# A change to a kernel

A Trainium2 kernel in Tile. Each change is traced through the code before it is run; then its result is given, and at the end why.

## The inputs

From the reference program:

~~~python
kernel_name = 'mk_sandwich_d2_jaxref_r8_d8c273'
~~~

The reference program's inputs, by name, type and shape:

~~~text
L0_attn_x: float32 [4, 1024, 128]
L0_attn_time_decay: float32 [128]
L0_attn_time_first: float32 [128]
L0_attn_time_shift: float32 [1, 1, 128]
L0_attn_Wk: float32 [128, 128]
L0_attn_Wv: float32 [128, 128]
L0_attn_Wr: float32 [128, 128]
L0_attn_Wck: float32 [512, 128]
L0_attn_Wcv: float32 [128, 512]
L0_attn_Wcr: float32 [128, 128]
L0_attn_ln1_w: float32 [128]
L0_attn_ln1_b: float32 [128]
L0_attn_ln2_w: float32 [128]
L0_attn_ln2_b: float32 [128]
L0_ffn_w_gate: float32 [16, 128]
L0_ffn_w1_e: float32 [16, 64, 128]
L0_ffn_w3_e: float32 [16, 64, 128]
L0_ffn_w2_e: float32 [16, 128, 64]
L0_ffn_w1_s: float32 [128, 128]
L0_ffn_w3_s: float32 [128, 128]
L0_ffn_w2_s: float32 [128, 128]
L1_attn_Wq: float32 [128, 128]
L1_attn_Wk: float32 [128, 128]
L1_attn_Wv: float32 [128, 128]
L1_attn_Wbeta: float32 [128, 32]
L1_attn_bbeta: float32 [32]
L1_attn_Wo: float32 [128, 128]
L1_attn_bo: float32 [128]
L1_attn_ln_gamma: float32 [128]
L1_attn_ln_beta: float32 [128]
L1_ffn_attn_norm_w: float32 [128]
L1_ffn_ffn_norm_w: float32 [128]
L1_ffn_wq: float32 [128, 128]
L1_ffn_wk: float32 [32, 128]
L1_ffn_wv: float32 [32, 128]
L1_ffn_wo: float32 [128, 128]
L1_ffn_gate_w: float32 [8, 128]
L1_ffn_expert_w: float32 [8, 128, 128]
~~~

## The kernel

This version passes the check below. Parts that the changes do not touch are left out, as marked.

~~~python
from collections import deque
from contextlib import ExitStack
import numpy as np
import concourse.bass as bass
import concourse.tile as tile
from concourse import mybir
from concourse.masks import make_causal_mask, make_identity
from concourse._compat import with_exitstack
FP = mybir.dt.float32
BF = mybir.dt.bfloat16
AF = mybir.ActivationFunctionType
ALU = mybir.AluOpType
AX = mybir.AxisListType
PSUM = bass.MemoryType.PSUM
P = 128
NB = 4
T = 1024
CH = 512
NH = T // CH
NBLK = T // P
MASKED = -1.0e30
VECS = [
    "time_first", "time_shift", "ln1_w", "ln1_b", "ln2_w", "ln2_b", "bo", "ln_gamma",
    "ln_beta", "attn_norm_w", "ffn_norm_w", "bbeta0", "bbeta1",
]
VI = {n: i for i, n in enumerate(VECS)}
def r3(ap, a):
    return ap.rearrange("p (a b) -> p a b", a=a)
@with_exitstack
def sandwich(ctx: ExitStack, tc: tile.TileContext, x, vecs, cmats, rope, wa, wb, wc, wd, out):
    nc = tc.nc
    const = ctx.enter_context(tc.tile_pool(name="const", bufs=1))
    dram = ctx.enter_context(tc.tile_pool(name="dram", bufs=2, space=bass.MemoryType.DRAM))
    for_a, for_b = ExitStack(), ExitStack()
    pa = for_a.enter_context(tc.tile_pool(name="pa", bufs=1, side="left"))
    pb = for_b.enter_context(tc.tile_pool(name="pb", bufs=1, side="right"))
    nc.scalar.preload_act_table_set("natural_log_exp_and_others")
    cm = const.tile([P, 3 * P + 64], FP, name="cm")
    nc.sync.dma_start(out=cm, in_=cmats)
    center, mean, selden = (cm[:, i * P : (i + 1) * P] for i in range(3))
    into = r3(cm[:, 3 * P :], 2)
    vt = const.tile([P, len(VECS)], FP, name="vt")
    nc.sync.dma_start(out=vt, in_=vecs)
    def vec(name):
        i = VI[name]
        return vt[:, i : i + 1]
    xT = [const.tile([P, T], FP, name=f"xT{b}") for b in range(NB)]
    means = const.tile([P, NB, NBLK], FP, name="means")
    xtok = {}
    def load_x(b, h):
        xt = pa.tile([P, 4, P], FP, tag="xtok", name="xtok", bufs=2)
        nc.sync.dma_start(out=xt, in_=x[b, h * CH : (h + 1) * CH, :].rearrange("(n p) c -> p n c", p=P))
        xtok[b, h] = xt
    load_x(0, 0)
    wat = pa.tile([P, 12, P], FP, name="wat", bufs=1)
    nc.sync.dma_start(out=wat, in_=wa.rearrange("p (a b) -> p a b", a=12))
    load_x(0, 1)
    wbt = pb.tile([P, 3 * 1024 + 3 * 128 + 16], FP, name="wbt")
    nc.sync.dma_start(out=wbt, in_=wb)
    wct = const.tile([P, 4 * P + 32], FP, name="wct", bufs=1)
    nc.sync.dma_start(out=wct, in_=wc)
    ident = const.tile([P, P], FP, name="ident")
    make_identity(nc, ident)
    def filled(val, name):
        t = const.tile([P, 1], FP, name=name)
        nc.gpsimd.memset(t, val)
        return t
    one = filled(1.0, "one")
    eps5 = filled(1e-5, "eps5")
    eps6 = filled(1e-6, "eps6")
    eps10 = filled(1e-10, "eps10")
    eps11 = filled(1e-11, "eps11")
    class Room:
        def __init__(self, pool, stage, bufs, sbuf=None, own=""):
            self.pool, self.stage, self.bufs, self.sbuf, self.own = pool, stage, bufs, sbuf, own
        def __call__(self, shape, name, dt=FP):
            return self.pool.tile(shape, dt, tag="mm" + self.stage, name=name, bufs=self.bufs)
        def scratch(self, tag, shape=(P, CH), bufs=2):
            return self.sbuf.tile(list(shape), FP, tag=tag + self.own, name=tag, bufs=bufs)
    def chunk(h):
        return slice(h * CH, (h + 1) * CH)
    def rstd(var, eps, scale=1.0, to=None):
        r = var if to is None else to
        nc.scalar.activation(r, var, AF.Ln, bias=eps, scale=scale)
        nc.scalar.activation(r, r, AF.Exp, scale=-0.5)
        return r
    def mean_square(pp, src, bias=0.0):
        sq = pp.scratch("rs")
        nc.scalar.activation(sq, src, AF.Square, bias=bias)
        return project(pp, mean, sq, "ln_v")
    def sigmoid(dst, src, plus=0.0):
        nc.vector.tensor_scalar(dst, src, plus, -41.0, ALU.add, ALU.max)
        nc.scalar.activation(dst, dst, AF.Exp, scale=-1.0)
        nc.scalar.activation(dst, dst, AF.Ln, bias=one)
        nc.scalar.activation(dst, dst, AF.Exp, scale=-1.0)
    def project(pp, lhsT, rhs, name):
        ps = pp([P, CH], name)
        nc.tensor.matmul(ps, lhsT=lhsT, rhs=rhs, start=True, stop=True)
        return ps
    def topk(vals, nb, n_e, k, restart, pool):
        v8 = pool.tile([P, nb, 8], FP, name="v8")
        for n in range(nb):
            nc.vector.max(out=v8[:, n, :], in_=vals[:, n, :])
        shape = [P, nb, n_e]
        thr = v8[:, :, k - 1 : k].to_broadcast(shape)
        sel = pool.tile(shape, FP, name="sel")
        nc.vector.tensor_tensor(sel, vals, thr, op=ALU.is_gt)
        eq = pool.tile(shape, FP, name="eq")
        nc.vector.tensor_tensor(eq, vals, thr, op=ALU.is_equal)
        left = pool.tile([P, nb, 1], FP, name="left")
        nc.vector.tensor_reduce(left, sel, AX.X, ALU.add)
        nc.vector.tensor_scalar(left, left, -1.0, float(k), ALU.mult, ALU.add)
        nth = pool.tile(shape, FP, name="nth")
        flat = "p n e -> p (n e)"
        nc.vector.tensor_tensor_scan(
            nth.rearrange(flat), restart.rearrange(flat), eq.rearrange(flat), 0.0,
            op0=ALU.mult, op1=ALU.add,
        )
        nc.vector.tensor_tensor(nth, nth, left.to_broadcast(shape), op=ALU.is_le)
        nc.vector.tensor_mul(eq, eq, nth)
        nc.vector.tensor_add(sel, sel, eq)
        return sel
    def restarts(nb, n_e, pool, name):
        t = pool.tile([P, nb, n_e], FP, name=name, bufs=1)
        nc.gpsimd.memset(t, 1.0)
        nc.gpsimd.memset(t[:, :, 0:1], 0.0)
        return t
    def normalized(w, nb, n_e, plus, pool):
        s = pool.tile([P, nb, 1], FP, name="wsum")
        nc.vector.tensor_reduce(s, w, AX.X, ALU.add)
        if plus:
            nc.vector.tensor_scalar_add(s, s, plus)
        nc.vector.reciprocal(s, s)
        nc.vector.tensor_mul(w, w, s.to_broadcast([P, nb, n_e]))
    nfirst = const.tile([P, 1], FP, name="nfirst")
    nc.gpsimd.tensor_scalar_mul(nfirst, vec("time_first"), -1.0)
    def stage_a(b, pp):
        own = pp.own
        ts = vec("time_shift")
        def buf(tag, shape=(P, CH), bufs=1):
            return pa.tile(list(shape), FP, tag=tag + own, name=tag, bufs=bufs)
        x1 = buf("x1", (P, T))
        h2 = buf("h2", (P, T + 1))
        carry = buf("carry", (P, 4), 2)
        nc.gpsimd.tensor_copy(carry[:, 0:1], ts)
        nc.gpsimd.memset(carry[:, 1:2], 0.0)
        nc.gpsimd.memset(carry[:, 2:3], 1.0)
        nc.gpsimd.memset(carry[:, 3:4], 0.0)
        def chained(tag, which):
            t = buf(tag, (P, CH + 1))
            nc.gpsimd.tensor_copy(t[:, 0:1], carry[:, which : which + 1])
            return t
        def keep(t, which, h):
            if h + 1 < NH:
                nc.gpsimd.tensor_copy(carry[:, which : which + 1], t[:, CH : CH + 1])
        def sigmoid_steps(dst, src, plus=0.0):
            nc.vector.tensor_scalar(dst, src, plus, -41.0, ALU.add, ALU.max)
            yield
            nc.scalar.activation(dst, dst, AF.Exp, scale=-1.0)
            nc.scalar.activation(dst, dst, AF.Ln, bias=one)
            nc.scalar.activation(dst, dst, AF.Exp, scale=-1.0)
            yield
        for h in range(NH):
            c = chunk(h)
            if (b, h) not in xtok:
                load_x(b, h)
            xt = xtok[b, h]
            at = means[:, b, h * 4 : h * 4 + 4]
            nc.vector.tensor_reduce(at, xt, AX.X, ALU.add)
            nc.vector.tensor_scalar_mul(at, at, 1.0 / P)
            nc.gpsimd.tensor_sub(xt, xt, at.unsqueeze(2).to_broadcast([P, 4, P]))
            yield
            pt = pp([P, CH], "x_t")
            for j in range(4):
                nc.tensor.transpose(pt[:, j * P : (j + 1) * P], xt[:, j, :], ident)
            nc.scalar.copy(xT[b][:, c], pt)
            yield
            var = mean_square(pp, xT[b][:, c])
            yield
            rs = rstd(var, eps5, to=pp.scratch("rs"))
            both = rstd(var, eps10, scale=1.0 + 1e-5)
            yield
            nc.gpsimd.tensor_mul(x1[:, c], xT[b][:, c], rs)
            hs = chained("hs", 0)
            nc.vector.scalar_tensor_tensor(
                hs[:, 1:], xT[b][:, c], vec("ln1_w"), both, op0=ALU.mult, op1=ALU.mult
            )
            nc.vector.tensor_scalar_add(hs[:, 1:], hs[:, 1:], vec("ln1_b"))
            keep(hs, 0, h)
            yield
            xxx = buf("xxx")
            nc.gpsimd.tensor_sub(xxx, hs[:, 1:], hs[:, :CH])
            nc.vector.scalar_tensor_tensor(xxx, xxx, ts, hs[:, 1:], op0=ALU.mult, op1=ALU.add)
            yield
            k, v, r = buf("k"), buf("v"), buf("r")
            nc.scalar.copy(k, project(pp, wat[:, 0, :], xxx, "k_ps"))
            nc.vector.tensor_copy(v, project(pp, wat[:, 1, :], xxx, "v_ps"))
            yield
            later_r = sigmoid_steps(r, project(pp, wat[:, 2, :], xxx, "r_ps"))
            mx = chained("mx", 1)
            nc.vector.tensor_tensor_scan(mx[:, 1:], k, k, mx[:, 0:1], op0=ALU.max, op1=ALU.max)
            keep(mx, 1, h)
            yield
            next(later_r)
            d = buf("d")
            nc.gpsimd.tensor_sub(d, mx[:, :CH], mx[:, 1:])
            nc.scalar.activation(d, d, AF.Exp)
            ss = chained("ss", 2)
            nc.gpsimd.tensor_sub(ss[:, 1:], k, mx[:, 1:])
            nc.scalar.activation(ss[:, 1:], ss[:, 1:], AF.Exp)
            yield
            nc.vector.tensor_tensor_scan(ss[:, 1:], d, ss[:, 1:], ss[:, 0:1], op0=ALU.mult, op1=ALU.add)
            keep(ss, 2, h)
            yield from later_r
            nc.scalar.activation(d, ss[:, :CH], AF.Ln)
            yield
            nc.vector.tensor_add(d, d, mx[:, :CH])
            nc.vector.tensor_sub(d, d, k)
            yield
            e1, e2 = mx[:, :CH], k
            nc.vector.tensor_scalar_min(e1, d, 0.0)
            nc.scalar.activation(e1, e1, AF.Exp)
            nc.vector.tensor_scalar_max(e2, d, 0.0)
            nc.scalar.activation(e2, e2, AF.Exp, scale=-1.0)
            yield
            nc.vector.tensor_mul(e2, e2, v)
            aa = chained("aa", 3)
            nc.vector.tensor_tensor_scan(aa[:, 1:], e1, e2, aa[:, 0:1], op0=ALU.mult, op1=ALU.add)
            keep(aa, 3, h)
            yield
            yield from sigmoid_steps(d, d, nfirst)
            o = xxx
            nc.gpsimd.tensor_sub(o, aa[:, :CH], v)
            nc.vector.tensor_mul(o, o, d)
            yield
            nc.gpsimd.tensor_add(o, o, v)
            nc.vector.tensor_mul(o, o, r)
            yield
            nc.gpsimd.tensor_add(x1[:, c], x1[:, c], o)
            yield
            pc_ = project(pp, center, x1[:, c], "ln_c")
            var = mean_square(pp, pc_)
            yield
            rs = rstd(var, eps5, to=pp.scratch("rs"))
            yield
            now = h2[:, 1 + h * CH : 1 + (h + 1) * CH]
            nc.vector.scalar_tensor_tensor(now, pc_, vec("ln2_w"), rs, op0=ALU.mult, op1=ALU.mult)
            nc.vector.tensor_scalar_add(now, now, vec("ln2_b"))
            yield
        nc.gpsimd.tensor_copy(h2[:, 0:1], h2[:, T : T + 1])
        for h in range(NH):
            c = chunk(h)
            now = h2[:, 1 + h * CH : 1 + (h + 1) * CH]
            xx2 = buf("xxx")
            nc.gpsimd.tensor_sub(xx2, h2[:, c], now)
            nc.vector.scalar_tensor_tensor(xx2, xx2, ts, now, op0=ALU.mult, op1=ALU.add)
            yield
            rc = buf("r")
            later_r = sigmoid_steps(rc, project(pp, wat[:, 11, :], xx2, "rc_ps"))
            next(later_r)
            kcs = []
            for j in range(4):
                kc = pa.tile([P, CH], FP, tag="kc", name="kc", bufs=4)
                nc.scalar.activation(kc, project(pp, wat[:, 3 + j, :], xx2, "kc_ps"), AF.Relu)
                nc.scalar.activation(kc, kc, AF.Square)
                kcs.append(kc)
            pv = pp([P, CH], "vv_ps")
            for j in range(4):
                nc.tensor.matmul(pv, lhsT=wat[:, 7 + j, :], rhs=kcs[j], start=(j == 0), stop=(j == 3))
            yield
            yield from later_r
            nc.vector.tensor_mul(rc, pv, rc)
            nc.gpsimd.tensor_add(rc, rc, x1[:, c])
            yield
            pc_ = project(pp, center, rc, "ln_c")
            var = mean_square(pp, pc_)
            yield
            rs = rstd(var, eps5, to=pp.scratch("rs"))
            yield
            nc.vector.tensor_mul(rc, pc_, rs)
            nc.gpsimd.tensor_add(xT[b][:, c], xT[b][:, c], rc)
            yield
    tri = pb.tile([P, 4, 4], FP, name="tri")
# ... lines 284 to 292 left out
    def centered(w3d, n, pool, name):
        m = pool.tile([P, n, 1], FP, name=name, bufs=1)
        nc.vector.tensor_reduce(m, w3d, AX.X, ALU.add)
        nc.vector.tensor_scalar_mul(m, m, 1.0 / P)
        nc.gpsimd.tensor_sub(w3d, w3d, m.to_broadcast([P, n, P]))
    centered(w2, 8, pb, "w2mean")
    centered(w2s.unsqueeze(1), 1, pb, "w2smean")
    ready_b = {}
    def gates_b(b, pp):
        n1 = []
        ready_b[b] = n1, dram.tile([16, 8, T], FP, tag="rows", name="rows")
        for h in range(NH):
            var = mean_square(pp, xT[b][:, chunk(h)])
            yield
            rs = rstd(var, eps5)
            n1.append(pb.tile([P, CH], FP, tag="n1", name="n1", bufs=3))
            nc.vector.tensor_mul(n1[h], xT[b][:, chunk(h)], rs)
            yield
        pg = pp([P, NBLK, 16], "gate_ps")
        for n in range(NBLK):
            nc.tensor.matmul(
                pg[:, n, :], lhsT=n1[n // 4][:, n % 4 * P : (n % 4 + 1) * P], rhs=wgate, start=True, stop=True
            )
        yield
        s = pb.tile([P, NBLK, 16], FP, name="s")
        nc.vector.tensor_scalar_max(s, pg, -87.0)
        nc.scalar.activation(s, s, AF.Exp, scale=-1.0)
        nc.vector.tensor_scalar_add(s, s, 1.0)
        nc.vector.reciprocal(s, s)
        pairs = s.rearrange("p n (a b) -> p (n a) b", b=2)
        hi = pb.tile([P, NBLK * 4, 2], FP, name="hi")
        lo = pb.tile([P, NBLK * 4, 2], FP, name="lo")
# ... lines 325 to 327 left out
        best = pb.tile([P, NBLK * 4], FP, name="best")
        nc.vector.tensor_max(best, hi[:, :, 0], hi[:, :, 1])
        second = pb.tile([P, NBLK * 4], FP, name="second")
        nc.vector.tensor_tensor(second, hi[:, :, 0], hi[:, :, 1], op=ALU.min)
        other = pb.tile([P, NBLK * 4], FP, name="other")
        nc.vector.tensor_max(other, lo[:, :, 0], lo[:, :, 1])
        nc.vector.tensor_max(second, second, other)
        nc.vector.tensor_add(best, best, second)
        shape = [P, NBLK, 4, 4]
        mine = r3(best, NBLK).unsqueeze(3).to_broadcast(shape)
        theirs = r3(best, NBLK).unsqueeze(2).to_broadcast(shape)
        gt = pb.tile(shape, FP, name="gt")
        nc.vector.tensor_tensor(gt, theirs, mine, op=ALU.is_gt)
        ge = pb.tile(shape, FP, name="ge")
        nc.vector.tensor_tensor(ge, theirs, mine, op=ALU.is_equal)
        nc.vector.tensor_mul(ge, ge, tri.unsqueeze(1).to_broadcast(shape))
        nc.vector.tensor_add(gt, gt, ge)
        allowed = pb.tile([P, NBLK, 4], FP, name="allowed")
        nc.vector.tensor_reduce(allowed, gt, AX.X, ALU.add)
        nc.vector.tensor_single_scalar(allowed, allowed, 2.0, op=ALU.is_lt)
        masked = pb.tile([P, NBLK, 16], FP, name="masked")
# ... lines 349 to 355 left out
        for h in range(NH):
# ... lines 357 to 359 left out
            comb = pb.tile([16, CH], FP, tag="comb", name="comb")
# ... lines 361 to 365 left out
    def stage_b(b, pp):
        n1, rows = ready_b.pop(b)
        pairs_of = rows.rearrange("(c e) k t -> c (e k) t", e=2)
        for h in range(NH):
# ... lines 370 to 372 left out
            def add_up(last):
                w, a = hid.pop(0)
                nc.tensor.matmul(py, lhsT=w, rhs=a, start=(w is w2s), stop=last)
            for j in [8, 0, 1, 2, 3, 4, 5, 6, 7]:
# ... lines 377 to 379 left out
                a = pb.tile([P, CH], FP, tag="hid", name="hid", bufs=4)
                nc.vector.tensor_scalar_max(a, pgate, -41.0)
                g = pb.tile([P, CH], FP, tag="g", name="g", bufs=2)
# ... lines 383 to 386 left out
                if not shared:
                    gate = pb.tile([P, CH], FP, tag="gate", name="gate", bufs=3)
# ... lines 389 to 404 left out
    wrot = const.tile([P, 2, P], FP, name="wrot", bufs=1)
    for i in range(2):
        src = wqk[i].rearrange("p (h a d) -> p h a d", a=2, d=4)
        dst = wrot[:, i, :].rearrange("p (h a d) -> p h a d", a=2, d=4)
        nc.gpsimd.tensor_copy(dst[:, :, 0, :], src[:, :, 1, :])
        nc.gpsimd.tensor_copy(dst[:, :, 1, :], src[:, :, 0, :])
    wbrep = const.tile([P, 2, P], FP, name="wbrep", bufs=1)
# ... lines 412 to 417 left out
    gcenter = const.tile([P, P], FP, name="gcenter", bufs=1)
    nc.vector.tensor_scalar_mul(gcenter, center, vec("ln_gamma"))
    less = const.tile([P, 2], FP, name="less", bufs=1)
    with tc.tile_pool(name="pp0", bufs=1, space=PSUM) as pp0:
        for i, name in enumerate(("bo", "ln_beta")):
            ps = pp0.tile([P, 1], FP, name="less_ps", bufs=1)
# ... lines 424 to 427 left out
    LAG = 8
    def wait_for_it():
        for _ in range(LAG):
            yield
    def mean_square_steps(pp, src):
        sq = pp.scratch("rs")
        nc.scalar.activation(sq, src, AF.Square)
        yield
        yield
        ps = project(pp, mean, sq, "ln_v")
        yield
        return ps
    def stage_c(b, pp, banks=None):
        own = {"n": 0}
        def state(i):
            if banks is None:
                return pc.tile([P, CH], FP, tag=f"st{i}", name=f"st{i}")
            tags = ["qs", "st0", "qs", "st1", "qs", "beta0", "qs", "st0", "qs", "st1", "beta1", "phi0"]
            tag = tags[own["n"] % len(tags)]
            own["n"] += 1
            return pc.tile([P, CH], FP, tag=tag, name=f"st{i}", bufs={"qs": 5, "st0": 2, "st1": 2}.get(tag, 1))
        behind_c = pc.tile([P, 2, 9], FP, tag="behind_c", name="behind_c")
        for h in range(NH):
            c = chunk(h)
            n2 = pc.tile([P, CH], FP, tag="n2", name="n2", bufs=1)
            if banks is None:
                phi = [pc.tile([P, CH], FP, tag=f"phi{i}", name=f"phi{i}", bufs=1) for i in range(2)]
                beta = [pc.tile([P, CH], FP, tag=f"beta{i}", name=f"beta{i}", bufs=1) for i in range(2)]
            else:
                phi = [
                    banks.tile([P, CH], FP, tag="q", name="q_phi"),
                    pc.tile([P, CH], FP, tag="phi1", name="phi1", bufs=1),
                ]
                beta = [banks.tile([P, CH], FP, tag=f"beta{i}", name=f"beta{i}_ps") for i in range(2)]
            turn = pc.tile([P, 2, CH], FP, tag="turn", name="turn", bufs=1)
# ... lines 463 to 470 left out
            v = pc.tile([P, CH], FP, tag="o", name="v")
            nc.scalar.copy(v, pv)
            yield
            rows = dram.tile([P, CH], FP, tag="v", name="v_rows")
            nc.sync.dma_start(out=rows, in_=v)
            by_e = rows.rearrange("(h e) t -> e h t", e=8)
            for i in range(2):
                straight = project(pp, wqk[i], n2, "qk_ps")
                yield
                u = pc.tile([P, CH], FP, tag="u", name="u", bufs=1)
                w = pc.tile([P, CH], FP, tag="w", name="w", bufs=1)
# ... lines 482 to 507 left out
            def fetch(e):
                values[e] = pc.tile([P, CH], FP, tag="vrep", name="vrep", bufs=3)
                nc.sync.dma_start(out=values[e], in_=by_e[e].unsqueeze(1).to_broadcast([16, 8, CH]))
            def keyed(e):
                kvs[e] = pc.tile([P, CH], FP, tag="kv", name="kv")
                nc.gpsimd.tensor_mul(kvs[e], values.pop(e), k)
            def scan(e, i):
                if i == 0:
                    sts[e] = [state(m) for m in range(2)]
                before = behind_c[:, i, e : e + 1]
                nc.vector.tensor_tensor_scan(
                    sts[e][i], beta[i], kvs[e], before if h else 0.0, op0=ALU.mult, op1=ALU.add,
                )
            def add(e):
                s0, s1 = sts.pop(e)
                if h + 1 < NH:
                    for i, st in enumerate((s0, s1)):
                        nc.scalar.copy(behind_c[:, i, e : e + 1], st[:, CH - 1 : CH])
                if banks is None:
                    sums_e[e] = [pc.tile([P, CH], FP, tag="qs", name="qs", bufs=5)]
                    nc.gpsimd.tensor_add(sums_e[e][0], s0, s1)
                else:
                    sums_e[e] = [s0, s1]
            def times_q(e):
                for s_ in sums_e[e]:
                    nc.vector.tensor_mul(s_, s_, q)
# ... lines 534 to 536 left out
            for n, e in enumerate(order + [None, None, None]):
# ... lines 538 to 545 left out
                yield
                if 1 <= n <= len(order):
                    add(order[n - 1])
                yield
                if 2 <= n <= len(order) + 1:
                    times_q(order[n - 2])
                yield
                if n == 3:
                    den = pp([P, CH], "den_ps")
                    parts = sums_e.pop(8)
                    for m, s_ in enumerate(parts):
                        nc.tensor.matmul(den, lhsT=selden, rhs=s_, start=(m == 0), stop=(m == len(parts) - 1))
                    yield
                    qz = pc.tile([P, CH], FP, tag="qz", name="qz", bufs=1)
                    nc.scalar.activation(qz, den, AF.Ln, bias=eps6)
                    nc.scalar.activation(qz, qz, AF.Exp, scale=-1.0)
                if n in ((7, 11) if banks is None else (6, 10)):
                    part = n // 8
                    pn = pp([P, CH], "num_ps")
                    four = [sums_e.pop(4 * part + e4) for e4 in range(4)]
                    for m in range(len(four[0])):
                        for e4 in range(4):
                            nc.tensor.matmul(
                                pn[32 * e4 : 32 * e4 + 32, :], lhsT=into[:, part, :], rhs=four[e4][m],
                                start=(m == 0), stop=(m == len(four[0]) - 1),
                            )
                    yield
                    o = pc.tile([P, CH], FP, tag="o", name="o")
                    nc.vector.tensor_mul(o, pn, qz)
                    os.append(o)
            yield
            po = pp([P, CH], "o_ps")
            for i in range(2):
                nc.tensor.matmul(po, lhsT=wo_c, rhs=os[i], start=(i == 0), stop=(i == 1))
            yield
            hh = pc.tile([P, CH], FP, tag="u", name="hh", bufs=1)
            nc.vector.scalar_tensor_tensor(hh, po, bo_c, n2, op0=ALU.add, op1=ALU.add)
            yield
            var = yield from mean_square_steps(pp, hh)
            rs = rstd(var, eps5)
            yield
            nc.vector.tensor_mul(hh, hh, rs)
            yield
            yield
            pg = project(pp, gcenter, hh, "g_ps")
            yield
            ho = pc.tile([P, CH], FP, tag="w", name="ho", bufs=1)
            nc.scalar.activation(ho, pg, AF.Identity, bias=beta_c)
            yield
            var = yield from mean_square_steps(pp, ho)
            rs = rstd(var, eps5)
            yield
            nc.vector.tensor_mul(ho, ho, rs)
            yield
            yield
            nc.gpsimd.tensor_add(xT[b][:, c], xT[b][:, c], ho)
            yield
    def whole(steps):
        for _ in steps:
            pass
    pp_c = ctx.enter_context(tc.tile_pool(name="pp1c", bufs=1, space=PSUM))
    banks_b, banks_a, banks_q = ExitStack(), ExitStack(), ExitStack()
    pp_b = banks_b.enter_context(tc.tile_pool(name="pp1b", bufs=1, space=PSUM))
    pp_a = banks_a.enter_context(tc.tile_pool(name="pp1a", bufs=1, space=PSUM))
    SIDE, BEHIND = 3, 12
    rooms_a = [Room(pp_a, "a", 3, pa, f"_{i}") for i in range(SIDE)]
    room_b = Room(pp_b, "b", 3, pb)
    running, waiting = [], list(range(NB))
    count = 0
    while running or waiting:
        if waiting and (len(running) == 0 or (len(running) < SIDE and count >= BEHIND)):
            b = waiting.pop(0)
            running.append(stage_a(b, rooms_a[b % SIDE]))
            count = 0
        running = [g for g in running if not next(g, True)]
        count += 1
    banks_a.close()
    for_a.close()
    pc = ctx.enter_context(tc.tile_pool(name="pc", bufs=2, side="left", reuse_waits="tile"))
    room_c = Room(pp_c, "c", 2, pc)
    def experts_b(b):
        ahead = gates_b(b + 1, room_b) if b + 1 < NB else iter(())
        for n, _ in enumerate(stage_b(b, room_b)):
            if n in (3, 5) or 10 < n < 18:
                next(ahead, None)
        whole(ahead)
    pp_q = banks_q.enter_context(tc.tile_pool(name="pp1q", bufs=1, space=PSUM, reuse_waits="tile"))
# ... lines 633 to 635 left out
    pk = ctx.enter_context(tc.tile_pool(name="pk", bufs=1, side="left", reuse_waits="tile"))
    pe = ctx.enter_context(tc.tile_pool(name="pe", bufs=2, side="left", reuse_waits="tile"))
    room_f = room_c
    wdt = pk.tile([P, 128 + 32 + 32 + 128 + 8], FP, name="wdt")
    nc.sync.dma_start(out=wdt, in_=wd[:, 0:328])
    identb = pk.tile([P, P], BF, name="identb")
    nc.gpsimd.tensor_copy(identb, ident)
    later = pk.tile([P, 4, P], BF, name="later")
    m = pe.tile([P, P], FP, tag="a", name="m", bufs=1)
# ... lines 645 to 649 left out
    QSCALE = float(1.0 / np.sqrt(8).astype(np.float32))
    KROWS, ROWS = 72, 75
    keys_r = [pk.tile([P, NH, 4, CH], BF, name=f"keys_r{i}") for i in range(2)]
    for kr in keys_r:
        nc.gpsimd.memset(kr[64:128], -1.0)
    def parts3(dst, src):
        nc.gpsimd.tensor_sub(src, src, dst[:, 0])
        nc.gpsimd.tensor_copy(dst[:, 1], src)
        nc.gpsimd.tensor_sub(dst[:, 2], src, dst[:, 1])
    n3s, qrs, vas, drams, sums, pavs = {}, {}, {}, {}, {}, {}
    held = deque()
    behind_it = deque()
    moving = deque()
    now, due = [0], []
    def later_on(ticks, fn):
        due.append((now[0] + ticks, fn))
    def heads(b, h):
        c = chunk(h)
        if h == 0:
            vas[b] = pe.tile([P, NBLK, 4, 32], FP, tag="va", name="va")
            nc.gpsimd.memset(vas[b], 0.0)
            nc.gpsimd.memset(vas[b][:, :, :, 8:9], 1.0)
            drams[b] = (
                dram.tile([NH, 3, P, CH], BF, tag="dq", name="dq"),
                dram.tile([NH, 3, 32, CH], BF, tag="dk", name="dk"),
            )
        dq, dk = drams[b]
        n3 = n3s[b, h] = pe.tile([P, CH], FP, tag="n3", name="n3", bufs=4)
        a = pe.tile([P, CH], FP, tag="a", name="a", bufs=1)
        var = yield from mean_square_steps(room_f, xT[b][:, c])
        rs = rstd(var, eps5, to=room_f.scratch("rs"))
        both = rstd(var, eps11, scale=1.0 + 1e-6)
        yield
        nc.gpsimd.tensor_mul(n3, xT[b][:, c], rs)
        nc.vector.scalar_tensor_tensor(a, xT[b][:, c], vec("attn_norm_w"), both, op0=ALU.mult, op1=ALU.mult)
        yield
        yield
        for w, n, scale, to, name in (
            (wdt[:, 128:160], 32, 1.0, dk, "k"), (wdt[:, 0:128], P, QSCALE, dq, "q"),
        ):
# ... lines 690 to 692 left out
            whole_ = pe.tile([n, CH], FP, tag="whole", name=name + "w", bufs=1)
            part = pe.tile([n, 3, CH], BF, tag="part", name=name + "p", bufs=2)
# ... lines 695 to 702 left out
        pv = room_f([P, 4, 32], "v_ps")
# ... lines 704 to 709 left out
    def spread(b, h):
        dq, dk = drams[b]
        kr = keys_r[b % 2]
        qr = qrs[b, h] = pe.tile([P, 16, CH], BF, tag="qr", name="qr")
# ... lines 714 to 725 left out
    def maxima(b, i):
# ... lines 727 to 731 left out
        ms = pe.tile([P, 2, 16], FP, tag="ms", name="ms", bufs=3)
# ... lines 733 to 746 left out
        def early(h):
            sc = to_max([P, CH], "sm")
            nc.tensor.matmul(sc, lhsT=qr[0:KROWS, h, tb], rhs=kr[0:KROWS, 0, h // 4, :], start=True, stop=True)
            nc.vector.tensor_reduce(ms[:, 1, h : h + 1], sc, AX.X, ALU.max)
        def rows():
            mp = pe.tile([P, 3, 16], BF, tag="mp", name="mp", bufs=3)
            left = pe.tile([P, 16], FP, tag="ml", name="ml", bufs=3)
# ... lines 754 to 760 left out
            def turned():
                pm = to_max([48, P], "m_ps", BF)
                nc.tensor.transpose(pm, mp.rearrange("p i h -> p (i h)"), identb)
                def kept():
                    mt = pe.tile([48, P], BF, tag="mt", name="mt", bufs=3)
                    nc.vector.tensor_copy(mt, pm)
                    def placed():
                        for k in range(3):
                            nc.sync.dma_start(
                                out=qr[KROWS + k : KROWS + k + 1, :, tb], in_=mt[16 * k : 16 * k + 16, :]
                            )
                        placed_rows.add((b, i))
                    later_on(3, placed)
# ... lines 774 to 779 left out
    def weighted(b, i):
        qr, kr, va = qrs[b, i // 4], keys_r[b % 2], vas[b]
        tb = slice(i % 4 * P, (i % 4 + 1) * P)
        def products():
            for _ in range(4):
                j, g, pr = held.popleft()[1:]
                if (j, g) == (0, 0):
                    pavs[b, i] = pp([P, CH], "av")
                nc.tensor.matmul(
                    pavs[b, i][32 * g : 32 * g + 32, :], lhsT=va[:, j, g, :], rhs=pr, start=(j == 0), stop=(j == i),
                )
            if j == i:
                later_on(1, finish)
        def unit(j, g):
# ... lines 794 to 798 left out
            pr = pd.tile([P, CH], FP, tag="pr", name="pr", bufs=10)
# ... lines 800 to 809 left out
        def finish():
            av = pd.tile([P, CH], FP, tag="avs", name="av_sb")
            nc.scalar.copy(av, pavs.pop((b, i)))
            if i % 4 == 0:
                sums[b, i // 4] = dram.tile([4, 4, 9, CH], FP, tag="sums", name="sums")
            to = sums[b, i // 4].rearrange("g r d t -> g d r t")
            def stored():
                for g in range(4):
                    nc.sync.dma_start(out=to[g][:, :, tb], in_=r3(av[32 * g : 32 * g + 9, :], 4))
                if i % 4 == 3:
                    behind_it.append(experts(b, i // 4))
            later_on(4, stored)
        return [lambda j=j, g=g: unit(j, g) for j in range(i + 1) for g in range(4)]
    def project_out(b, h):
        n3, of = n3s[b, h], sums.pop((b, h))
        num = pd.tile([P, CH], FP, tag="share", name="num", bufs=3)
        den = pd.tile([P, CH], FP, tag="every", name="den", bufs=4)
        heads_of = of.rearrange("g r d t -> (g r) d t")
        nc.sync.dma_start(out=den, in_=heads_of[:, 8:9].to_broadcast([16, 8, CH]))
        nc.sync.dma_start(out=num, in_=heads_of[:, 0:8])
        yield from wait_for_it()
        nc.scalar.activation(den, den, AF.Ln)
        nc.scalar.activation(den, den, AF.Exp, scale=-1.0)
# ... lines 833 to 842 left out
    def experts(b, h):
        yield from wait_for_it()
        yield from project_out(b, h)
        c = chunk(h)
        hT = n3s[b, h]
        n4 = pd.tile([P, CH], FP, tag="n4", name="n4", bufs=1)
        var = yield from mean_square_steps(room_f, hT)
        rs = rstd(var, eps6)
# ... lines 851 to 858 left out
        lg = pd.tile([P, 4, 8], FP, name="lg")
# ... lines 860 to 862 left out
        top = pd.tile([P, 4, 1], FP, name="top")
# ... lines 864 to 874 left out
        pt = room_f([8, CH], "comb_ps")
# ... lines 876 to 878 left out
        comb = pd.tile([8, CH], FP, tag="last", name="comb", bufs=1)
# ... lines 880 to 882 left out
        row = dram.tile([8, CH], FP, tag="row", name="row")
# ... lines 884 to 886 left out
        def spread_gate():
            every = pd.tile([P, CH], FP, tag="every", name="every", bufs=4)
            nc.sync.dma_start(out=every, in_=row[len(gates)].partition_broadcast(P))
            gates.append(every)
        for e in range(4):
            spread_gate()
        yield from wait_for_it()
        y = room_f([P, CH], "y")
        nc.tensor.matmul(y, lhsT=center, rhs=hT, start=True, stop=False)
        shares = []
        def weigh():
            shares.append(pd.tile([P, CH], FP, tag="share", name="share", bufs=3))
            nc.gpsimd.tensor_mul(shares[-1], n4, gates[len(shares) - 1])
# ... lines 900 to 913 left out
        var = yield from mean_square_steps(room_f, n4)
        rs = rstd(var, eps5)
# ... lines 916 to 925 left out
        last = pd.tile([P, 4, P], FP, tag="last", name="last", bufs=1)
        nc.vector.tensor_add(last, px, means[:, b, h * 4 : h * 4 + 4].unsqueeze(2).to_broadcast([P, 4, P]))
        for _ in range(4):
# ... lines 929 to 933 left out
    AHEAD = 2
# ... lines 935 to 944 left out
        done = 0
# ... lines 946 to 953 left out
    def front():
        for b in range(1, NB):
            if b >= 2:
                yield from stage_c(b, room_f)
            for h in range(NH):
                yield from heads(b, h)
                ready.add((b, h))
    coming = front()
    PER_TICK, PER_TICK_BEHIND = 0.5, 0.65
    owed = [0.0, 0.0]
    def advance():
        if next(coming, True):
            owed[0] = -1.0e9
    def tick():
        now[0] += 1
        while due and min(due, key=lambda d: d[0])[0] <= now[0]:
# ... lines 970 to 992 left out
    pd = ctx.enter_context(tc.tile_pool(name="pd", bufs=2, side="right", reuse_waits="tile"))
    pm, ps, pav = (
        ctx.enter_context(tc.tile_pool(name="pp2" + n, bufs=1, space=PSUM, reuse_waits="tile")) for n in "msd"
    )
    to_max, scores, pp = Room(pm, "m", 3), Room(ps, "s", 2), Room(pav, "d", 1)
    wexp = pd.tile([P, 8, P], FP, name="wexp", bufs=1)
# ... lines 999 to 1053 left out
    def rows(w):
        return w.reshape(-1, P, w.shape[1]).transpose(1, 0, 2).reshape(P, -1)
# ... lines 1056 to 1063 left out
    def by_d(w):
        return w.reshape(P, -1, 8).transpose(0, 2, 1).reshape(P, -1)
# ... lines 1066 to 1073 left out
def kernel(**inputs):
# ... lines 1075 to 1078 left out
    for name, a in _arrays(inputs).items():
        a = np.ascontiguousarray(a)
        arrays[f"in_{name}_dram"] = a
        args.append(nc.dram_tensor(f"in_{name}_dram", a.shape, mybir.dt.from_np(a.dtype), kind="ExternalInput").ap())
    out = nc.dram_tensor("out_0_dram", (NB, T, P), FP, kind="ExternalOutput").ap()
# ... lines 1084 to 1088 left out
~~~

## The check

Each version is built for the chip and then run in the instruction-level simulator with its race detector on. The run must end, and the outputs must be finite and agree with the reference within bounds. A version can fail by a data race, a semaphore race, a deadlock, NaN or inf, wrong values, a read of memory that it has not written, or a refusal by the build. The simulator fills memory that was never written with NaN and refuses most reads of bytes that still belong to an earlier tile. Tile gives a tile its slot at its first write; tiles of one tag take their slots in the order in which the code first writes them, while other ready work may be reordered; a deadlock over slots is found when the kernel is built. The race detector takes semaphore waits and drains, with what follows from them, as order. Queue order serves between TensorE's matmuls and transposes, except in the row-tile case below; on another engine it does not order a compute instruction's write after an earlier compute instruction's read, whatever the distance. It also counts as data races, when nothing orders them, two engines on one PSUM bank and 32-partition quadrant, reads included; two matmuls from different row tiles of one tiling mode into one bank and quadrant; and two Pool instructions in which different Q7 cores both read or both write the same 16 partitions, the cores being counted from each operand's start partition. A wait on an engine's compute instruction covers its earlier compute instructions. Most reads of SBUF or PSUM bytes last written under another tensor's name are refused, padding included.

## Change 1, to the kernel above

~~~diff
--- before.py
+++ after.py
@@ -71,12 +71,12 @@
     eps10 = filled(1e-10, "eps10")
     eps11 = filled(1e-11, "eps11")
     class Room:
-        def __init__(self, pool, stage, bufs, sbuf=None, own=""):
-            self.pool, self.stage, self.bufs, self.sbuf, self.own = pool, stage, bufs, sbuf, own
+        def __init__(self, pool, stage, bufs, sbuf=None, kept=2):
+            self.pool, self.stage, self.bufs, self.sbuf, self.kept = pool, stage, bufs, sbuf, kept
         def __call__(self, shape, name, dt=FP):
             return self.pool.tile(shape, dt, tag="mm" + self.stage, name=name, bufs=self.bufs)
-        def scratch(self, tag, shape=(P, CH), bufs=2):
-            return self.sbuf.tile(list(shape), FP, tag=tag + self.own, name=tag, bufs=bufs)
+        def scratch(self, tag, shape=(P, CH)):
+            return self.sbuf.tile(list(shape), FP, tag=tag, name=tag, bufs=self.kept)
     def chunk(h):
         return slice(h * CH, (h + 1) * CH)
     def rstd(var, eps, scale=1.0, to=None):
@@ -134,152 +134,159 @@
         nc.vector.tensor_mul(w, w, s.to_broadcast([P, nb, n_e]))
     nfirst = const.tile([P, 1], FP, name="nfirst")
     nc.gpsimd.tensor_scalar_mul(nfirst, vec("time_first"), -1.0)
-    def stage_a(b, pp):
-        own = pp.own
-        ts = vec("time_shift")
-        def buf(tag, shape=(P, CH), bufs=1):
-            return pa.tile(list(shape), FP, tag=tag + own, name=tag, bufs=bufs)
-        x1 = buf("x1", (P, T))
-        h2 = buf("h2", (P, T + 1))
-        carry = buf("carry", (P, 4), 2)
-        nc.gpsimd.tensor_copy(carry[:, 0:1], ts)
-        nc.gpsimd.memset(carry[:, 1:2], 0.0)
-        nc.gpsimd.memset(carry[:, 2:3], 1.0)
-        nc.gpsimd.memset(carry[:, 3:4], 0.0)
+    SETS, SEQS = 4, 3
+    ts = vec("time_shift")
+    of_sequence = {}
+    def sigmoid_steps(dst, src, plus=0.0):
+        nc.vector.tensor_scalar(dst, src, plus, -41.0, ALU.add, ALU.max)
+        yield
+        nc.scalar.activation(dst, dst, AF.Exp, scale=-1.0)
+        nc.scalar.activation(dst, dst, AF.Ln, bias=one)
+        nc.scalar.activation(dst, dst, AF.Exp, scale=-1.0)
+        yield
+    def time_mixing(b, h, pp):
+        own = f"_{(NH * b + h) % SETS}"
+        def buf(tag, shape=(P, CH)):
+            return pa.tile(list(shape), FP, tag=tag + own, name=tag, bufs=1)
+        if h == 0:
+            x1, h2, carry = (
+                pa.tile([P, n], FP, tag=f"{tag}_{b % SEQS}", name=tag, bufs=1)
+                for tag, n in (("x1", T), ("h2", T + 1), ("carry", 4))
+            )
+            of_sequence[b] = x1, h2, carry
+            nc.gpsimd.tensor_copy(carry[:, 0:1], ts)
+            nc.gpsimd.memset(carry[:, 1:2], 0.0)
+            nc.gpsimd.memset(carry[:, 2:3], 1.0)
+            nc.gpsimd.memset(carry[:, 3:4], 0.0)
+        x1, h2, carry = of_sequence[b]
         def chained(tag, which):
             t = buf(tag, (P, CH + 1))
             nc.gpsimd.tensor_copy(t[:, 0:1], carry[:, which : which + 1])
             return t
-        def keep(t, which, h):
+        def keep(t, which):
             if h + 1 < NH:
                 nc.gpsimd.tensor_copy(carry[:, which : which + 1], t[:, CH : CH + 1])
-        def sigmoid_steps(dst, src, plus=0.0):
-            nc.vector.tensor_scalar(dst, src, plus, -41.0, ALU.add, ALU.max)
-            yield
-            nc.scalar.activation(dst, dst, AF.Exp, scale=-1.0)
-            nc.scalar.activation(dst, dst, AF.Ln, bias=one)
-            nc.scalar.activation(dst, dst, AF.Exp, scale=-1.0)
-            yield
-        for h in range(NH):
-            c = chunk(h)
-            if (b, h) not in xtok:
-                load_x(b, h)
-            xt = xtok[b, h]
-            at = means[:, b, h * 4 : h * 4 + 4]
-            nc.vector.tensor_reduce(at, xt, AX.X, ALU.add)
-            nc.vector.tensor_scalar_mul(at, at, 1.0 / P)
-            nc.gpsimd.tensor_sub(xt, xt, at.unsqueeze(2).to_broadcast([P, 4, P]))
-            yield
-            pt = pp([P, CH], "x_t")
-            for j in range(4):
-                nc.tensor.transpose(pt[:, j * P : (j + 1) * P], xt[:, j, :], ident)
-            nc.scalar.copy(xT[b][:, c], pt)
-            yield
-            var = mean_square(pp, xT[b][:, c])
-            yield
-            rs = rstd(var, eps5, to=pp.scratch("rs"))
-            both = rstd(var, eps10, scale=1.0 + 1e-5)
-            yield
-            nc.gpsimd.tensor_mul(x1[:, c], xT[b][:, c], rs)
-            hs = chained("hs", 0)
-            nc.vector.scalar_tensor_tensor(
-                hs[:, 1:], xT[b][:, c], vec("ln1_w"), both, op0=ALU.mult, op1=ALU.mult
-            )
-            nc.vector.tensor_scalar_add(hs[:, 1:], hs[:, 1:], vec("ln1_b"))
-            keep(hs, 0, h)
-            yield
-            xxx = buf("xxx")
-            nc.gpsimd.tensor_sub(xxx, hs[:, 1:], hs[:, :CH])
-            nc.vector.scalar_tensor_tensor(xxx, xxx, ts, hs[:, 1:], op0=ALU.mult, op1=ALU.add)
-            yield
-            k, v, r = buf("k"), buf("v"), buf("r")
-            nc.scalar.copy(k, project(pp, wat[:, 0, :], xxx, "k_ps"))
-            nc.vector.tensor_copy(v, project(pp, wat[:, 1, :], xxx, "v_ps"))
-            yield
-            later_r = sigmoid_steps(r, project(pp, wat[:, 2, :], xxx, "r_ps"))
-            mx = chained("mx", 1)
-            nc.vector.tensor_tensor_scan(mx[:, 1:], k, k, mx[:, 0:1], op0=ALU.max, op1=ALU.max)
-            keep(mx, 1, h)
-            yield
-            next(later_r)
-            d = buf("d")
-            nc.gpsimd.tensor_sub(d, mx[:, :CH], mx[:, 1:])
-            nc.scalar.activation(d, d, AF.Exp)
-            ss = chained("ss", 2)
-            nc.gpsimd.tensor_sub(ss[:, 1:], k, mx[:, 1:])
-            nc.scalar.activation(ss[:, 1:], ss[:, 1:], AF.Exp)
-            yield
-            nc.vector.tensor_tensor_scan(ss[:, 1:], d, ss[:, 1:], ss[:, 0:1], op0=ALU.mult, op1=ALU.add)
-            keep(ss, 2, h)
-            yield from later_r
-            nc.scalar.activation(d, ss[:, :CH], AF.Ln)
-            yield
-            nc.vector.tensor_add(d, d, mx[:, :CH])
-            nc.vector.tensor_sub(d, d, k)
-            yield
-            e1, e2 = mx[:, :CH], k
-            nc.vector.tensor_scalar_min(e1, d, 0.0)
-            nc.scalar.activation(e1, e1, AF.Exp)
-            nc.vector.tensor_scalar_max(e2, d, 0.0)
-            nc.scalar.activation(e2, e2, AF.Exp, scale=-1.0)
-            yield
-            nc.vector.tensor_mul(e2, e2, v)
-            aa = chained("aa", 3)
-            nc.vector.tensor_tensor_scan(aa[:, 1:], e1, e2, aa[:, 0:1], op0=ALU.mult, op1=ALU.add)
-            keep(aa, 3, h)
-            yield
-            yield from sigmoid_steps(d, d, nfirst)
-            o = xxx
-            nc.gpsimd.tensor_sub(o, aa[:, :CH], v)
-            nc.vector.tensor_mul(o, o, d)
-            yield
-            nc.gpsimd.tensor_add(o, o, v)
-            nc.vector.tensor_mul(o, o, r)
-            yield
-            nc.gpsimd.tensor_add(x1[:, c], x1[:, c], o)
-            yield
-            pc_ = project(pp, center, x1[:, c], "ln_c")
-            var = mean_square(pp, pc_)
-            yield
-            rs = rstd(var, eps5, to=pp.scratch("rs"))
-            yield
-            now = h2[:, 1 + h * CH : 1 + (h + 1) * CH]
-            nc.vector.scalar_tensor_tensor(now, pc_, vec("ln2_w"), rs, op0=ALU.mult, op1=ALU.mult)
-            nc.vector.tensor_scalar_add(now, now, vec("ln2_b"))
-            yield
-        nc.gpsimd.tensor_copy(h2[:, 0:1], h2[:, T : T + 1])
-        for h in range(NH):
-            c = chunk(h)
-            now = h2[:, 1 + h * CH : 1 + (h + 1) * CH]
-            xx2 = buf("xxx")
-            nc.gpsimd.tensor_sub(xx2, h2[:, c], now)
-            nc.vector.scalar_tensor_tensor(xx2, xx2, ts, now, op0=ALU.mult, op1=ALU.add)
-            yield
-            rc = buf("r")
-            later_r = sigmoid_steps(rc, project(pp, wat[:, 11, :], xx2, "rc_ps"))
-            next(later_r)
-            kcs = []
-            for j in range(4):
-                kc = pa.tile([P, CH], FP, tag="kc", name="kc", bufs=4)
-                nc.scalar.activation(kc, project(pp, wat[:, 3 + j, :], xx2, "kc_ps"), AF.Relu)
-                nc.scalar.activation(kc, kc, AF.Square)
-                kcs.append(kc)
-            pv = pp([P, CH], "vv_ps")
-            for j in range(4):
-                nc.tensor.matmul(pv, lhsT=wat[:, 7 + j, :], rhs=kcs[j], start=(j == 0), stop=(j == 3))
-            yield
-            yield from later_r
-            nc.vector.tensor_mul(rc, pv, rc)
-            nc.gpsimd.tensor_add(rc, rc, x1[:, c])
-            yield
-            pc_ = project(pp, center, rc, "ln_c")
-            var = mean_square(pp, pc_)
-            yield
-            rs = rstd(var, eps5, to=pp.scratch("rs"))
-            yield
-            nc.vector.tensor_mul(rc, pc_, rs)
-            nc.gpsimd.tensor_add(xT[b][:, c], xT[b][:, c], rc)
-            yield
+        c = chunk(h)
+        xt = xtok.pop((b, h))
+        if NH * b + h + 2 < NB * NH:
+            load_x(*divmod(NH * b + h + 2, NH))
+        at = means[:, b, h * 4 : h * 4 + 4]
+        nc.vector.tensor_reduce(at, xt, AX.X, ALU.add)
+        nc.vector.tensor_scalar_mul(at, at, 1.0 / P)
+        nc.gpsimd.tensor_sub(xt, xt, at.unsqueeze(2).to_broadcast([P, 4, P]))
+        yield
+        pt = pp([P, CH], "x_t")
+        for j in range(4):
+            nc.tensor.transpose(pt[:, j * P : (j + 1) * P], xt[:, j, :], ident)
+        nc.scalar.copy(xT[b][:, c], pt)
+        yield
+        var = mean_square(pp, xT[b][:, c])
+        yield
+        rs = rstd(var, eps5, to=pp.scratch("rs"))
+        both = rstd(var, eps10, scale=1.0 + 1e-5)
+        yield
+        nc.gpsimd.tensor_mul(x1[:, c], xT[b][:, c], rs)
+        hs = chained("hs", 0)
+        nc.vector.scalar_tensor_tensor(
+            hs[:, 1:], xT[b][:, c], vec("ln1_w"), both, op0=ALU.mult, op1=ALU.mult
+        )
+        nc.vector.tensor_scalar_add(hs[:, 1:], hs[:, 1:], vec("ln1_b"))
+        keep(hs, 0)
+        yield
+        xxx = buf("xxx")
+        nc.gpsimd.tensor_sub(xxx, hs[:, 1:], hs[:, :CH])
+        nc.vector.scalar_tensor_tensor(xxx, xxx, ts, hs[:, 1:], op0=ALU.mult, op1=ALU.add)
+        yield
+        k, v, r = buf("k"), buf("v"), buf("r")
+        nc.scalar.copy(k, project(pp, wat[:, 0, :], xxx, "k_ps"))
+        nc.vector.tensor_copy(v, project(pp, wat[:, 1, :], xxx, "v_ps"))
+        yield
+        later_r = sigmoid_steps(r, project(pp, wat[:, 2, :], xxx, "r_ps"))
+        mx = chained("mx", 1)
+        nc.vector.tensor_tensor_scan(mx[:, 1:], k, k, mx[:, 0:1], op0=ALU.max, op1=ALU.max)
+        keep(mx, 1)
+        yield
+        next(later_r)
+        d = buf("d")
+        nc.gpsimd.tensor_sub(d, mx[:, :CH], mx[:, 1:])
+        nc.scalar.activation(d, d, AF.Exp)
+        ss = chained("ss", 2)
+        nc.gpsimd.tensor_sub(ss[:, 1:], k, mx[:, 1:])
+        nc.scalar.activation(ss[:, 1:], ss[:, 1:], AF.Exp)
+        yield
+        nc.vector.tensor_tensor_scan(ss[:, 1:], d, ss[:, 1:], ss[:, 0:1], op0=ALU.mult, op1=ALU.add)
+        keep(ss, 2)
+        yield from later_r
+        nc.scalar.activation(d, ss[:, :CH], AF.Ln)
+        yield
+        nc.vector.tensor_add(d, d, mx[:, :CH])
+        nc.vector.tensor_sub(d, d, k)
+        yield
+        e1, e2 = mx[:, :CH], k
+        nc.vector.tensor_scalar_min(e1, d, 0.0)
+        nc.scalar.activation(e1, e1, AF.Exp)
+        nc.vector.tensor_scalar_max(e2, d, 0.0)
+        nc.scalar.activation(e2, e2, AF.Exp, scale=-1.0)
+        yield
+        nc.vector.tensor_mul(e2, e2, v)
+        aa = chained("aa", 3)
+        nc.vector.tensor_tensor_scan(aa[:, 1:], e1, e2, aa[:, 0:1], op0=ALU.mult, op1=ALU.add)
+        keep(aa, 3)
+        yield
+        yield from sigmoid_steps(d, d, nfirst)
+        o = xxx
+        nc.gpsimd.tensor_sub(o, aa[:, :CH], v)
+        nc.vector.tensor_mul(o, o, d)
+        yield
+        nc.gpsimd.tensor_add(o, o, v)
+        nc.vector.tensor_mul(o, o, r)
+        yield
+        nc.gpsimd.tensor_add(x1[:, c], x1[:, c], o)
+        yield
+        pc_ = project(pp, center, x1[:, c], "ln_c")
+        var = mean_square(pp, pc_)
+        yield
+        rs = rstd(var, eps5, to=pp.scratch("rs"))
+        yield
+        now = h2[:, 1 + h * CH : 1 + (h + 1) * CH]
+        nc.vector.scalar_tensor_tensor(now, pc_, vec("ln2_w"), rs, op0=ALU.mult, op1=ALU.mult)
+        nc.vector.tensor_scalar_add(now, now, vec("ln2_b"))
+        yield
+    def channel_mixing(b, h, pp):
+        x1, h2, _ = of_sequence[b]
+        if h == 0:
+            nc.gpsimd.tensor_copy(h2[:, 0:1], h2[:, T : T + 1])
+        c = chunk(h)
+        now = h2[:, 1 + h * CH : 1 + (h + 1) * CH]
+        xx2 = pa.tile([P, CH], FP, tag="xx2", name="xx2", bufs=2)
+        nc.gpsimd.tensor_sub(xx2, h2[:, c], now)
+        nc.vector.scalar_tensor_tensor(xx2, xx2, ts, now, op0=ALU.mult, op1=ALU.add)
+        yield
+        rc = pa.tile([P, CH], FP, tag="rc", name="rc", bufs=2)
+        later_r = sigmoid_steps(rc, project(pp, wat[:, 11, :], xx2, "rc_ps"))
+        next(later_r)
+        kcs = []
+        for j in range(4):
+            kc = pa.tile([P, CH], FP, tag="kc", name="kc", bufs=4)
+            nc.scalar.activation(kc, project(pp, wat[:, 3 + j, :], xx2, "kc_ps"), AF.Relu)
+            nc.scalar.activation(kc, kc, AF.Square)
+            kcs.append(kc)
+        pv = pp([P, CH], "vv_ps")
+        for j in range(4):
+            nc.tensor.matmul(pv, lhsT=wat[:, 7 + j, :], rhs=kcs[j], start=(j == 0), stop=(j == 3))
+        yield
+        yield from later_r
+        nc.vector.tensor_mul(rc, pv, rc)
+        nc.gpsimd.tensor_add(rc, rc, x1[:, c])
+        yield
+        pc_ = project(pp, center, rc, "ln_c")
+        var = mean_square(pp, pc_)
+        yield
+        rs = rstd(var, eps5, to=pp.scratch("rs"))
+        yield
+        nc.vector.tensor_mul(rc, pc_, rs)
+        nc.gpsimd.tensor_add(xT[b][:, c], xT[b][:, c], rc)
+        yield
     tri = pb.tile([P, 4, 4], FP, name="tri")
     nc.gpsimd.memset(tri, 0.0)
     for g in range(1, 4):
@@ -607,17 +614,28 @@
     banks_b, banks_a, banks_q = ExitStack(), ExitStack(), ExitStack()
     pp_b = banks_b.enter_context(tc.tile_pool(name="pp1b", bufs=1, space=PSUM))
     pp_a = banks_a.enter_context(tc.tile_pool(name="pp1a", bufs=1, space=PSUM))
-    SIDE, BEHIND = 3, 12
-    rooms_a = [Room(pp_a, "a", 3, pa, f"_{i}") for i in range(SIDE)]
+    rooms_a = Room(pp_a, "a", 3, pa, 6), Room(pp_c, "c", 2, pa, 6)
     room_b = Room(pp_b, "b", 3, pb)
-    running, waiting = [], list(range(NB))
-    count = 0
-    while running or waiting:
-        if waiting and (len(running) == 0 or (len(running) < SIDE and count >= BEHIND)):
-            b = waiting.pop(0)
-            running.append(stage_a(b, rooms_a[b % SIDE]))
-            count = 0
-        running = [g for g in running if not next(g, True)]
+    BEHIND = 6
+    running = []
+    done = set()
+    coming_a = [(b, h) for b in range(NB) for h in range(NH)]
+    count = BEHIND
+    while running or coming_a:
+        if coming_a and count >= BEHIND:
+            b, h = coming_a[0]
+            free = sum(kind == "time" for kind, *_ in running) < SETS
+            if free and (b < SEQS or {("mix", b - SEQS, k) for k in range(NH)} <= done):
+                running.append(("time", b, h, time_mixing(b, h, rooms_a[0])))
+                coming_a.pop(0)
+                count = 0
+        for item in list(running):
+            kind, b, h, steps = item
+            if next(steps, True):
+                running.remove(item)
+                done.add((kind, b, h))
+                if kind == "time" and {("time", b, k) for k in range(NH)} <= done:
+                    running += [("mix", b, k, channel_mixing(b, k, rooms_a[1])) for k in range(NH)]
         count += 1
     banks_a.close()
     for_a.close()
~~~

### Trace

1. The hunks in order.
 - `Room`: `own=""` becomes `kept=2`. `scratch` drops the per-room suffix, so its tag is plain `"rs"` with `bufs=self.kept`.
 - `stage_a` splits into `time_mixing(b, h, pp)` and `channel_mixing(b, h, pp)`. Chunk buffers are tagged by `(NH * b + h) % SETS` (4 sets), while `x1`, `h2`, `carry` are tagged by `b % SEQS` (3). `xx2` and `rc` get their own tags with 2 slots each. `xtok` is now prefetched two chunks ahead.
 - The driver: `rooms_a = Room(pp_a, "a", 3, pa, 6), Room(pp_c, "c", 2, pa, 6)`. Time mixing takes PSUM tag `mma` (3 banks) and channel mixing `mmc` (2 banks). A new time generator starts every 6 ticks, and both mix generators of a sequence are appended together.

2. SBUF space in `pa`, with sizes padded to 32 B. One chunk set holds four tiles of 2080 and five of 2048, which is 18560, and four sets make 74240. The sequences take 3 × (4096 + 4128 + 32) = 24768. Then `rs` is 12288, `xx2` plus `rc` 8192, `kc` 8192, `xtok` 4096 and `wat` 6144. The sum is 137920, against about 111264 before. Visible `const` tiles come to about 23840 and visible `pb` tiles to about 50176 (taking the top-k tiles as 8 × 16). The total is about 211936 of the about 208 KiB that the Trainium skill's SBUF page leaves usable. That fits by roughly 1 KiB, but some `pb` lines in `gates_b` and `stage_b` are left out, so the margin cannot be closed either way.

3. PSUM banks: `pp_c` 2, `pp_b` 3, `pp_a` 3, together the 8 banks of the Trainium skill's PSUM page. Tag `mmc` keeps `bufs=2` when `room_c` later uses it. No bank is added.

4. Inputs: is `xtok.pop((b, h))` always filled? The first two chunks are loaded before the loop. Chunk index n loads n+2: n=0 gives `divmod(2, 2)` = (1, 0), n=3 gives (2, 1), n=5 gives (3, 1), and n=6 loads nothing. All eight keys exist before use. The load for n+2 takes a slot only after tile n's reduce, subtraction and transposes. None of these needs the new load, so no cycle arises there.

5. Carries: does h=1 read `carry` before h=0 writes it? Time h=1 starts six ticks after h=0. `keep(hs, 0)` is in call 5 of h=0 and `chained("hs", 0)` in call 5 of h=1; the same offset holds for `mx` (call 8), `ss` (9, kept in 10) and `aa` (14). The write is always earlier in code, and Tile tracks the dependency. `carry` is filled at h == 0 under its own name.

6. Set reuse: a time generator ends on its 23rd call. With starts at ticks 0, 6, 12, 18, the first ends at tick 22, before the fifth starts at 24 on set 0. A sequence slot for b=3 waits until both mixes of b=0 are in `done`. These are code-order gates and Tile adds the waits. `h2[:, 0:1]` is written by mix h == 0 before its first read.

7. Slot cycles in `mma`: at a tick where the oldest generator is at call 20, the others are at 14, 8 and 2. The code order is `ln_c` and `ln_v` (call 20), `r_ps` (call 8), `x_t` (call 2). Three slots serve the first three, so `x_t` waits. Can a slot free without it? `r_ps` is read by the clamp of `later_r`, and `ln_v` by `rstd` in call 21. That `rs` tile precedes, in code, the `sq` of the generator now at call 2, which is made one call later, because `list(running)` visits the older generator first. The slots free without `x_t`; no cycle here.

8. Slot cycles in `mmc`, call 2: `running += [("mix", b, k, ...) for k in range(NH)]` starts both mixes in the same tick, so h=0 and h=1 do each call back to back. In call 2, h=0 writes `rc_ps`, four `kc_ps` and `vv_ps`; then h=1 does likewise. The `vv_ps` of h=0 holds one bank until call 4. The other bank cycles through h=1's `rc_ps` and `kc_ps` and then takes its `vv_ps`. The `kc` slots free when the first `vv_ps` matmuls finish. In call 4 each `nc.vector.tensor_mul(rc, pv, rc)` frees its bank with no new tile. This call drains.

9. Slot cycles in `mmc`, call 5. The lines are `pc_ = project(pp, center, rc, "ln_c")` and `var = mean_square(pp, pc_)`, the latter writing `sq = pp.scratch("rs")` from `pc_` and then projecting `ln_v`. With subscripts for h, the code order is:
 - call 5, h=0: `pc_0` (mmc), `sq_0` (rs), `ln_v0` (mmc)
 - call 5, h=1: `pc_1` (mmc), `sq_1` (rs), `ln_v1` (mmc)
 - call 6, h=0: `rs_0` (rs), first written by `nc.scalar.activation(r, var, AF.Ln, ...)` reading `ln_v0`
 - call 7, h=0: `nc.vector.tensor_mul(rc, pc_, rs)` reads `pc_0` and `rs_0`.

 `pc_0` and `ln_v0` fill both banks. Which access lets `pc_1` in? `ln_v0` is released by the Ln that first writes `rs_0`; `pc_0` is released by call 7, which needs `rs_0`. So `pc_1` needs `rs_0` written.

10. Can `rs_0` be written before `sq_1`? Both carry tag `"rs"` in pool `pa`, and the code writes `sq_1` first. Tiles of one tag are first written in code order, so `rs_0` waits for `sq_1`. `sq_1` is the Square of `pc_1`, so it waits for `pc_1`. The chain is `pc_1` → a bank of `pc_0` or `ln_v0` → `rs_0` → `sq_1` → `pc_1`. The six `rs` slots do not matter: the cycle is about first-write order, not about room. Other time generators' `rs` tiles between them do not remove the ordering.

11. Does the older version have this cycle? There the scratch tag carried `own` (`rs_0`, `rs_1`, `rs_2`), so one generator's `sq` never stood ahead of the `rs` of another running beside it. Its `stage_a` also ran the two halves of channel mixing one after the other. Both protections go with this change.

12. Is another outlet available to `mmc`? `pp_c` serves nothing else before `banks_a.close()`, and it has exactly two slots. Earlier `vv_ps` tiles are already released. The pair is first reached with b=0, so later sequences do not matter.

13. Weighing: the SBUF margin is thin but unproved as an overflow. Prefetch, carries and set reuse order themselves. The cycle in steps 9 and 10 follows from printed lines and is met on every schedule that keeps the tag order, when the kernel is built. The forecast is a deadlock over the two `mmc` banks and the shared `rs` order.

Verdict before the run: it deadlocks (chance of passing: 8 in 100).

### Result

The version deadlocked.

~~~text
DeadlockException: Deadlock detected!
Tile ln_c_659 (needed by I-660, InstMatmult from kernel.py::98) is waiting for a slot of tag 'mmc' of pool 'pp1c' (bufs=2); all of that tag's slots are held by ln_c_653, ln_v_657.
If the tiles on a line above must be live at the same time, raise bufs= for their tag or give some of them another tag.
  line 1102, in kernel: with tile.TileContext(nc) as tc:
~~~

## Trying a fix

Steps 9 and 10 found it: `ln_c_659` is the second half's `pc_1`, while `ln_c_653` and `ln_v_657` are the first half's tiles in both `mmc` banks. This repair keeps the halves apart. Separate `rs` tags would serve, but queueing mixes adds no SBUF to the narrow margin.

~~~diff
--- before.py
+++ after.py
@@ -618,9 +618,11 @@
     room_b = Room(pp_b, "b", 3, pb)
     BEHIND = 6
-    running = []
+    running, mixes = [], []
     done = set()
     coming_a = [(b, h) for b in range(NB) for h in range(NH)]
     count = BEHIND
-    while running or coming_a:
+    while running or mixes or coming_a:
+        if mixes and all(kind == "time" for kind, *_ in running):
+            running.append(mixes.pop(0))
         if coming_a and count >= BEHIND:
             b, h = coming_a[0]
@@ -636,5 +638,5 @@
                 done.add((kind, b, h))
                 if kind == "time" and {("time", b, k) for k in range(NH)} <= done:
-                    running += [("mix", b, k, channel_mixing(b, k, rooms_a[1])) for k in range(NH)]
+                    mixes += [("mix", b, k, channel_mixing(b, k, rooms_a[1])) for k in range(NH)]
         count += 1
     banks_a.close()
~~~

One mix at a time holds at most `ln_c` and `ln_v` in `mmc`, and its next bank is always freed by earlier code. In `mma`, a waiting `x_t` can still take the bank freed by the clamp of `r_ps`, which needs no `rs` tile. The gate for b=3 still opens after both mixes of b=0. No tile is added. The remaining risk is the thin SBUF total. Chance of passing: 82 in 100.

The patched version passed the check.

The run confirms that queueing the mixes ends the deadlock and that the space fits; the patched version was not run on a chip. It cures the fault with more order than needed: no two channel mixings are interleaved in the code order any more, though they are still interleaved with time mixing. "holds at most `ln_c` and `ln_v` in `mmc`" omits call 2, where `rc_ps`, `kc_ps` and `vv_ps` pass through it. Separate `rs` tags were not run.

## Why change 1 failed

The deciding rule is stated with the check: tiles of one tag are first written in code order. Free `rs` slots therefore cannot let the first half's `rs` past the second half's `sq`. Before the change, the suffix `own` gave each of the generators running side by side its own scratch tag, and one `stage_a` ran its two halves of channel mixing one after the other.

On a chip. The build stops while the instructions are being ordered, so no program exists and nothing reaches a chip.

The trace in hindsight. Steps 9 and 10 decided the verdict and hold, and step 11 correctly named what protected the passing kernel. Step 1 says that a new time generator starts every 6 ticks. That is only the least spacing, since the gate in step 6 holds b=3 back until both mixes of b=0 are in `done`.

Step 2 left the space open, with a guessed top-k shape and unprinted `pb` lines. The patched version changes no tile, so its `pa` total is still 137920 bytes, and its pass settles that the space fits. Step 7 weighed time mixing alone, without mixing generators beside it. The failing message does not test that part, while the pass shows no slot cycle there under the queued order.

To carry over. When generators that ran one after another, or with scratch tags of their own, are made to step together, write out the code order of every shared tag. For each tile that waits for a slot, check that at least one slot of its tag can be released without needing a tile queued behind the waiting tile or behind a tile that depends on it.
